# Moving the beta addition from the last node pass into the first-layer node pass, and the table sums of the last node pass from GpSimd to VectorE

A Trainium2 kernel in raw Bass, reviewed for correctness before it was run.

## The reference

~~~python
import numpy as np
import jax
import jax.numpy as jnp
def _softmax(x, axis=-1):
    return jax.nn.softmax(x, axis=axis)
def _gelu(x):
    return jax.nn.gelu(x, approximate=True)
def _silu(x):
    return jax.nn.silu(x)
def _sigmoid(x):
    return jax.nn.sigmoid(x)
def _layernorm(x, axis=-1, eps=1e-05):
    m = jnp.mean(x, axis=axis, keepdims=True)
    v = jnp.var(x, axis=axis, keepdims=True)
    return (x - m) / jnp.sqrt(v + eps)
def _scatter_add(tgt, idx, src, axis=0):
    return tgt.at[idx].add(src)
def _segment_sum(src, seg, n):
    return jax.ops.segment_sum(src, seg, n)
kernel_name = 'mk_gnn_preln_d2_gnn_r8_5cfd81'
def setup_inputs(seed: int=0):
    np.random.seed(seed)
    _w = jnp.asarray
    def _rec_inputs():
        import jax
        import jax.numpy as jnp
        _gk = jax.random.key(seed)
        x = -0.0003713 + 1 * jax.random.normal(jax.random.fold_in(_gk, 1), (6250, 128), jnp.float32)
        _s = jax.random.randint(jax.random.fold_in(_gk, 2), (100000,), 0, 6250, jnp.int32)
        _d = jax.random.randint(jax.random.fold_in(_gk, 3), (100000,), 0, 6250, jnp.int32)
        _loop = jnp.arange(6250, dtype=jnp.int32)
        src = jnp.concatenate([_s, _d, _loop])
        dst = jnp.concatenate([_d, _s, _loop])
        _o = jnp.argsort(dst, stable=True)
        src = src[_o]
        dst = dst[_o]
        edge_attr_128 = -2.25437e-05 + 0.999858 * jax.random.normal(jax.random.fold_in(_gk, 11), (206250, 128), jnp.float32)
        edge_weight = jax.random.uniform(jax.random.fold_in(_gk, 14), (206250,), jnp.float32, 0.0, 0.999999)
        return (x, src, dst, edge_attr_128, edge_weight)
    x, src, dst, edge_attr_128, edge_weight = _rec_inputs()
    def _L0_gnn_setup():
        import jax, jax.numpy as jnp
        import numpy as np
        N = 12500
        E = 200000
        F = 128
        U = 128
        key = jax.random.key(seed)
        k1, k2, k3, k4 = jax.random.split(key, 4)
        x = jax.random.normal(k1, (N, F), dtype=jnp.float32)
        edge_index = jax.random.randint(k2, (2, E), 0, N, dtype=jnp.int32)
        edge_weight = jax.random.uniform(k3, (E,), dtype=jnp.float32)
        glorot = (2.0 / (F + U)) ** 0.5
        kernel = jax.random.normal(k4, (F, U), dtype=jnp.float32) * glorot
        bias = jnp.zeros((U,), dtype=jnp.float32)
        return {'x': x, 'edge_index': edge_index, 'edge_weight': edge_weight, 'kernel': kernel, 'bias': bias}
    _L0_gnn_all = _L0_gnn_setup()
    _L0_gnn_in = {k: v for k, v in _L0_gnn_all.items() if k in ('kernel', 'bias')}
    del _L0_gnn_all
    def _L1_gnn_setup():
        import jax, jax.numpy as jnp
        import numpy as np
        N_NODES = 6250
        N_EDGES = 62500
        D = 128
        LEAKY_SLOPE = 0.01
        LN_EPS = 1e-05
        AGG_EPS = 1e-07
        key = jax.random.key(seed)
        ks = jax.random.split(key, 6)
        scale = 1.0 / np.sqrt(2 * D)
        return {'H': jax.random.normal(ks[0], (N_NODES, D), dtype=jnp.float32), 'E': jax.random.normal(ks[1], (N_EDGES, D), dtype=jnp.float32), 'ht': jax.random.randint(ks[2], (N_EDGES, 2), 0, N_NODES, dtype=jnp.int32), 'W_fwd': jax.random.normal(ks[3], (2 * D, D), dtype=jnp.float32) * scale, 'b_fwd': jnp.zeros((D,), dtype=jnp.float32), 'W_back': jax.random.normal(ks[4], (2 * D, D), dtype=jnp.float32) * scale, 'b_back': jnp.zeros((D,), dtype=jnp.float32), 'gamma': jnp.ones((D,), dtype=jnp.float32), 'beta': jnp.zeros((D,), dtype=jnp.float32)}
    _L1_gnn_all = _L1_gnn_setup()
    _L1_gnn_in = {k: v for k, v in _L1_gnn_all.items() if k in ('W_fwd', 'b_fwd', 'W_back', 'b_back', 'gamma', 'beta')}
    del _L1_gnn_all
    return {'x': x, 'src': src, 'dst': dst, 'edge_attr_128': edge_attr_128, 'edge_weight': edge_weight, 'L0_gnn_kernel': _L0_gnn_in['kernel'], 'L0_gnn_bias': _L0_gnn_in['bias'], 'L1_gnn_W_fwd': _L1_gnn_in['W_fwd'], 'L1_gnn_b_fwd': _L1_gnn_in['b_fwd'], 'L1_gnn_W_back': _L1_gnn_in['W_back'], 'L1_gnn_b_back': _L1_gnn_in['b_back'], 'L1_gnn_gamma': _L1_gnn_in['gamma'], 'L1_gnn_beta': _L1_gnn_in['beta']}
def reference(x, src, dst, edge_attr_128, edge_weight, L0_gnn_kernel, L0_gnn_bias, L1_gnn_W_fwd, L1_gnn_b_fwd, L1_gnn_W_back, L1_gnn_b_back, L1_gnn_gamma, L1_gnn_beta):
    import jax
    import jax.numpy as jnp
    def _L0_gnn_ref(x, edge_index, edge_weight, kernel, bias):
        import jax, jax.numpy as jnp
        import numpy as np
        N = 12500
        E = 200000
        F = 128
        U = 128
        num_nodes = x.shape[0]
        row, col = (edge_index[0], edge_index[1])
        loop_idx = jnp.arange(num_nodes, dtype=edge_index.dtype)
        row = jnp.concatenate([row, loop_idx])
        col = jnp.concatenate([col, loop_idx])
        w = jnp.concatenate([edge_weight, jnp.ones((num_nodes,), dtype=edge_weight.dtype)])
        deg = jax.ops.segment_sum(w, row, num_segments=num_nodes)
        dinv = jnp.where(deg > 0, jax.lax.rsqrt(deg), 0.0)
        w_norm = dinv[row] * w * dinv[col]
        h = x @ kernel
        msg = w_norm[:, None] * h[col]
        out = jax.ops.segment_sum(msg, row, num_segments=num_nodes)
        return jax.nn.relu(out + bias)
    def _L1_gnn_ref(H, E, ht, W_fwd, b_fwd, W_back, b_back, gamma, beta):
        import jax, jax.numpy as jnp
        import numpy as np
        N_NODES = 6250
        N_EDGES = 62500
        D = 128
        LEAKY_SLOPE = 0.01
        LN_EPS = 1e-05
        AGG_EPS = 1e-07
        n = H.shape[0]
        heads = ht[:, 0]
        tails = ht[:, 1]
        msg_fwd = jnp.concatenate([H[heads], E], axis=1) @ W_fwd + b_fwd
        msg_back = jnp.concatenate([H[tails], E], axis=1) @ W_back + b_back
        msg_dst = jnp.concatenate([tails, heads])
        messages = jnp.concatenate([msg_fwd, msg_back], axis=0)
        agg = jax.ops.segment_sum(messages, msg_dst, num_segments=n)
        cnt = jax.ops.segment_sum(jnp.ones(msg_dst.shape, H.dtype), msg_dst, num_segments=n)
        agg = agg / (cnt[:, None] + AGG_EPS)
        x = jnp.where(agg >= 0, agg, LEAKY_SLOPE * agg) + H
        mu = jnp.mean(x, axis=-1, keepdims=True)
        var = jnp.mean(jnp.square(x - mu), axis=-1, keepdims=True)
        return gamma * (x - mu) * jax.lax.rsqrt(var + LN_EPS) + beta
    edge_index = jnp.stack([src, dst])
    edge_index_t = jnp.stack([src, dst], axis=1)
    h = jnp.maximum(_layernorm(x, axis=-1), 0.0)
    x = x + _L0_gnn_ref(h, edge_index, edge_weight, L0_gnn_kernel, L0_gnn_bias)
    h = jnp.maximum(_layernorm(x, axis=-1), 0.0)
    x = x + _L1_gnn_ref(h, edge_attr_128, edge_index_t, L1_gnn_W_fwd, L1_gnn_b_fwd, L1_gnn_W_back, L1_gnn_b_back, L1_gnn_gamma, L1_gnn_beta)
    return x
_drawn_inputs = setup_inputs
def setup_inputs(seed=0):
    import zlib
    import numpy as np
    out = dict(_drawn_inputs(seed))
    spreads = {'L0_gnn_bias': (0.0, 0.1),
     'L1_gnn_b_fwd': (0.0, 0.268),
     'L1_gnn_b_back': (0.0, 0.1),
     'L1_gnn_gamma': (1.0, 0.2),
     'L1_gnn_beta': (0.0, 0.1)}
    factors = {}
    for name, (base, spread) in spreads.items():
        noise = np.random.default_rng([zlib.crc32(name.encode()), seed]).standard_normal(out[name].shape)
        drawn = base * np.exp(spread * noise) if base else spread * noise
        out[name] = jnp.asarray(drawn.astype(out[name].dtype))
    for name, factor in factors.items():
        out[name] = (out[name] * factor).astype(out[name].dtype)
    return out
~~~

## The kernel before

This version passed the check below.

Parts that the change does not touch are left out, as marked.

~~~python
from contextlib import ExitStack
import numpy as np
import concourse.bass as bass
from concourse import mybir
F32 = mybir.dt.float32
BF16 = mybir.dt.bfloat16
I16 = mybir.dt.int16
I32 = mybir.dt.int32
ALU = mybir.AluOpType
ACT = mybir.ActivationFunctionType
AX_X = mybir.AxisListType.X
N = 6250
E = 206250
F = 128
P = 128
NP, NT = 128, 50
J = 8
GE = P * J
NG = 2 * -(-E // (2 * GE))
EP = NG * GE
FULL = E // GE
EC = EP // P
ROWFULL, ROWTAIL = divmod(E, EC)
TAILP, TAILJ = divmod(E - FULL * GE, J)
PADKEY = N
SPARE = N + 1
ROWS = 6400
REC = 4
K = 4
LN_EPS = 1e-5
AGG_EPS = 1e-7
SLOPE = 0.01
WJ = 2 * J
SLOTS = 64
STEP = 4
NEAR = 16 * -(-(E // STEP + 1) // 16)
TILES = ROWS // P
COARSE, FINE = 128, 16
HEADS = EP // (COARSE * FINE)
HEADS_W = 4 * -(-HEADS // 4)
BEYOND = 8192
HI = -(-N // P)
SUPER = TILES // 2
S0 = 12
DS = SUPER - S0
DST0 = S0 * 2 * P
GPI = 4
W = 64
LIGHT = (0, 1, 2, 2 * DS - 1)
G1 = GPI * 2 * DS - len(LIGHT)
NB = NG - G1
GL = 4
PG = 4
GL_LAST = NB - PG - GL * (SUPER - 1)
PAIRS = P
HH = 2 * HI
ROUND = 12582912.0
PAT = 128.0
WHOLE, OVER = divmod(N, NP)
# ... lines 60 to 64 left out
EDGE_CUTS = (slice(0, 112), slice(112, ROWFULL))
def semaphores(nc, ctx, prefix):
    taken = []
    def sem(name):
        taken.append(nc.alloc_semaphore(prefix + name))
# ... lines 70 to 77 left out
def setup_and_degrees(nc, d):
    with ExitStack() as ctx:
        sb = lambda name, shape, dt=F32: ctx.enter_context(nc.sbuf_tensor(name, shape, dt))
        sem = semaphores(nc, ctx, "setup_")
        CUT = 10
        GT = 10
        HJ = 4 * J
        LAST = EC // HJ
        GB = P // J
        BLOCKS = -(-NG // GB)
        FILL = 7
# ... lines 89 to 190 left out
        SECTIONS = ((1, 8, "search_rows"), (8, 11, "offsets"), (11, 15, "search_edges"), (15, 17, "deviations"), (17, 22, "places"), (22, LAST // 2, None))
        block = ctx.enter_context(nc.Block())
        @block.sync
        def _(sp):
# ... lines 195 to 228 left out
            for m, (table, t) in enumerate(((d.offset_rows, rows_t[:, 0, :, :]), (d.key_rows, rows_t[:, 1, :, :].bitcast(I16)))):
                rows = table.rearrange("(r q) -> r q", q=P)
                sp.wait_ge(edges_copied, (m + 1) * len(fills) // 2)
                sp.dma_start(rows[0:whole * P, :].rearrange("(b p) q -> p b q", p=P), t[:, 0:whole, :]).then_inc(stored, 16)
                sp.dma_start(rows[whole * P:NG * J, :], t[0:rows_in(whole), whole, :]).then_inc(stored, 16)
            piece = lambda t, r: t[:, r * GT:(r + 1) * GT, :]
            for r in range(NT // GT):
                sp.wait_ge(g_ready, r + 1)
                sp.dma_start(piece(nodes(d.g), r), piece(x, r)).then_inc(stored, 16)
            sp.wait_ge(stored, 16 * (4 + NT // GT))
            sp.wait_ge(rec_stored, 16)
            sp.wait_ge(near_stored, 32)
            sp.wait_ge(cleared, 16 * CUT * K)
        @block.gpsimd
        def _(pool):
            nc.gpsimd.memset(d.ident[:], 0.0).then_inc(ident_ready, 1)
            nc.gpsimd.memset(d.ones[:], 1.0).then_inc(iota_ready, 1)
            nc.gpsimd.iota(iota_i[:], pattern=[[1, P]], base=0, channel_multiplier=0).then_inc(iota_ready, 1)
            nc.gpsimd.iota(d.part_i[:], pattern=[[0, J]], base=0, channel_multiplier=1).then_inc(iota_ready, 1)
            nc.gpsimd.iota(node_i[:], pattern=[[P, TILES]], base=0, channel_multiplier=1).then_inc(iota_ready, 1)
            pool.wait_ge(ident_ready, 1)
            nc.gpsimd.affine_select(out=d.ident[:], in_=d.ident[:], compare_op=ALU.not_equal, fill=1.0, base=0,
                                    pattern=[[-1, P]], channel_multiplier=1).then_inc(ident_ready, 1)
            pool.wait_ge(ident_ready, 2)
            nc.gpsimd.memset(zeros[:], 0.0).then_inc(zeroed, 1)
            def fetch(to, table, rows, t, landed):
                nc.gpsimd.indirect_dma_start(out=to, out_offset=None, in_=table,
# ... lines 256 to 273 left out
            for t in range(T0, TILES):
                fetch(near_w[:, t - T0, :], d.near_w, row_i[:, 2, :], t, near_w_in)
            nc.gpsimd.memset(d.attr_sums[:], 0.0).then_inc(ident_ready, 1)
        @block.scalar
        def _(act):
# ... lines 279 to 287 left out
            act.wait_ge(var_ready, 1)
            nc.scalar.activation(stat[:, 2, :], stat[:, 1, :], ACT.Sqrt).then_inc(std_ready, 1)
            for n, (m, b0, b1) in enumerate(fills):
                act.wait_ge(edges_turned, n + 1)
# ... lines 292 to 295 left out
                last.then_inc(edges_copied, 1)
            act.wait_ge(scale_ready, 1)
            for t in range(NT):
                nc.scalar.activation(x[:, t, :], x[:, t, :], ACT.Relu, bias=stat[:, 0, t:t + 1], scale=stat[:, 1, t:t + 1]).then_inc(normed, 1)
            for n, (t0, t1) in enumerate(batches):
                for m, kept in enumerate((d.lo, d.hi)):
                    act.wait_ge(places_turned, 2 * n + m + 1)
                    nc.scalar.copy(kept[:, t0:t1, :].rearrange("p t q -> p (t q)"), place_bank[2 * m + n % 2][:, 0:(t1 - t0) * P]).then_inc(places_copied, 1)
            act.wait_ge(var_ready, 2)
            nc.scalar.activation(stat[:, 2, :], deg[:], ACT.Sqrt).then_inc(std_ready, 1)
            for n, (t0, t1) in enumerate(w_batches):
                cols = slice(0, (t1 - t0) * P)
# ... lines 308 to 314 left out
        def _(dve):
# ... lines 316 to 410 left out
            def offsets():
# ... lines 412 to 414 left out
                nc.vector.tensor_copy(d.base_i[:], base_b[0:1, :])
                nc.vector.tensor_tensor(rel_f, dst_f, base_b[:].unsqueeze(2).to_broadcast([P, NG, J]), ALU.subtract).then_inc(rec_ready, 1)
                dve.wait_ge(rec_ready, 1)
                nc.vector.tensor_copy(flipped[:, 0, :].rearrange("p (g j) -> p g j", j=J), rel_f)
# ... lines 419 to 430 left out
            def deviations():
# ... lines 432 to 439 left out
                nc.vector.tensor_scalar(stat[:, 1, :], stat[:, 1, :], 1.0 / F, LN_EPS, ALU.mult, ALU.add).then_inc(var_ready, 1)
                dve.wait_ge(std_ready, 1)
                link(nc.vector.reciprocal(stat[:, 1, :], stat[:, 2, :]))
                nc.vector.tensor_tensor(stat[:, 0, :], stat[:, 0, :], stat[:, 1, :], ALU.mult).then_inc(scale_ready, 1)
            def places():
                place = d.iota[:, 0:SLOTS].unsqueeze(1).to_broadcast([P, TILES, SLOTS])
# ... lines 446 to 499 left out
            nc.vector.tensor_tensor(d.cnt[:], d.cnt_src[:], d.cnt_dst[:], ALU.add)
            dve.wait_ge(std_ready, 2)
            link(nc.vector.reciprocal(stat[:, 0, :], stat[:, 2, :]))
            link(nc.vector.tensor_tensor(d.dinv[:], stat[:, 0, :], has_edge[:], ALU.mult))
            dve.wait_ge(normed, NT)
            for r in range(NT // GT):
                part = x[:, r * GT:(r + 1) * GT, :]
                nc.vector.tensor_tensor(part, part, d.dinv[:, r * GT:(r + 1) * GT].unsqueeze(2).to_broadcast([NP, GT, F]), ALU.mult).then_inc(g_ready, 1)
            split_weights()
        @block.tensor
        def _(pe):
# ... lines 511 to 549 left out
            def chunks(i, h, first, last):
                pe.wait_ge(hot_ready, 2 * i + h + 1)
                count = EC - LAST * HJ if last else HJ
                for j in range(count):
                    done_with = nc.tensor.matmul(hist[:, 0:4 * NT], row_hot[:, h, j, :], col_w[:, h, j, :, :].rearrange("p s n -> p (s n)"),
                                                 start=first and j == 0, stop=last and j == count - 1)
                done_with.then_inc(hist_ready if last else hot_used, 1)
            pe.wait_ge(heads_in, 32)
            pe.wait_ge(iota_ready, 4)
# ... lines 559 to 570 left out
def dst_counts(nc, d):
    with ExitStack() as ctx:
        sb = lambda name, shape, dt=F32: ctx.enter_context(nc.sbuf_tensor("dc_" + name, shape, dt))
# ... lines 574 to 586 left out
        def _(pool):
            nc.gpsimd.memset(d.gcn_t[:], 0.0).then_inc(step, 1)
        @block.vector
        def _(dve):
# ... lines 591 to 626 left out
def first_layer(nc, d):
    with ExitStack() as ctx:
        sb = lambda nm, shape, dt=F32: ctx.enter_context(nc.sbuf_tensor("fl_" + nm, shape, dt))
        sem = semaphores(nc, ctx, "fl_")
        U = 4
        HP = PAIRS // 2
        HB = 4
        BLOCKS = -(-HI // HB)
        PB, QN = 4, 8
        BATCHES, GOES = HP // PB, HP // QN
# ... lines 637 to 741 left out
        def _(pool):
            def slot(i, kk, last):
                for gi in range(groups_in(i, kk)):
                    g, h = group(i, kk, gi), in_ring(i, kk, gi) % 2
                    for j in range(J):
# ... lines 747 to 751 left out
                        nc.gpsimd.indirect_dma_start(
                            out=d.tab_gcn[j % K], out_offset=bass.IndirectOffsetOnAxis(ap=to_i[:, in_ring(i, kk, gi), j:j + 1], axis=0),
                            in_=sums[:, h, j, :], in_offset=None, compute_op=ALU.add).then_inc(added[j % K], 16)
            nc.gpsimd.memset(d.gcn_t[:], 0.0).then_inc(gcn_zeroed, 1)
            loop(pool, slot)
            for k in range(K):
                pool.wait_ge(added[k], 16 * per_table * G1)
        @block.vector
        def _(dve):
# ... lines 761 to 764 left out
            def add_window(g):
# ... lines 766 to 768 left out
                at = bass.ds(base, P)
                nc.vector.tensor_tensor(d.attr_sums[:, at], d.attr_sums[:, at], win_bank[:, 0:P], ALU.add).then_inc(window_added, 1)
            def prepare(i, kk, gi, j, ahead):
                g, h = group(i, kk, gi), in_ring(i, kk, gi) % 2
# ... lines 773 to 936 left out
        def _(act):
# ... lines 938 to 957 left out
            def keep_pairs(k, kk, n):
# ... lines 959 to 961 left out
                to = mat[:, kk % 2, :, :, :].rearrange("p t b q -> p (t b) q")[:, :, n * PB:(n + 1) * PB]
                nc.scalar.copy(to, pair_bank[:, 0:PB * HH].rearrange("p (c k) -> p k c", c=PB)).then_inc(pair_copied, 1)
            make_pay(0, 0, 0, 0)
            def slot(i, kk, last):
# ... lines 966 to 982 left out
def edge_pass(nc, d, name, rows_from, row_at, key_row, tables, weighted=False, attr=False):
    width = tables[0].shape[1]
    key_lin = (d.src_key, d.dst_key)[key_row]
    with ExitStack() as ctx:
        sb = lambda nm, shape, dt=F32: ctx.enter_context(nc.sbuf_tensor(f"{name}_{nm}", shape, dt))
# ... lines 988 to 1002 left out
        B = 4
# ... lines 1004 to 1019 left out
        LAST = NG // 2 - 1
# ... lines 1021 to 1032 left out
        def _(sp):
            def half(i, h, first):
# ... lines 1035 to 1051 left out
                if attr and isinstance(g, int) and g == FULL:
                    at = g * GE + TAILP * J
                    sp.dma_start(flat(attrs[0:TAILP]), d.edge_attr[g * GE:at, :].rearrange("(p j) f -> p (j f)", j=J)).then_inc(attr_in[h], 16)
                    sp.dma_start(attrs[TAILP:TAILP + 1, h, 0:TAILJ, :].rearrange("p j f -> p (j f)"),
                                 d.edge_attr[at:E, :].rearrange("(p j) f -> p (j f)", p=1)).then_inc(tail_in, 16)
            loop(sp, half)
        @block.gpsimd
# ... lines 1059 to 1098 left out
        def _(dve):
            def half(i, h, first):
# ... lines 1101 to 1107 left out
                dve.wait_ge(key_in[h], 16 * (i + 1))
                nc.vector.tensor_tensor(same[:, h, :, :], by_chunk(key_b), shifted[:].unsqueeze(2).to_broadcast([P, J, P]), ALU.is_equal).then_inc(same_ready, 1)
                dve.wait_ge(same_ready, g + 1)
                nc.vector.tensor_tensor(earlier[:], same[:, h, :, :], d.before_me[:].unsqueeze(1).to_broadcast([P, J, P]), ALU.mult).then_inc(step, 1)
                nc.vector.tensor_tensor(to_f[:], d.spare[:], rec[:, h, key_row, :], ALU.subtract)
                dve.wait_ge(step, 6 * g + 2)
                nc.vector.reduce_sum(before[:], earlier[:], AX_X).then_inc(step, 1)
                dve.wait_ge(step, 6 * g + 3)
                nc.vector.tensor_scalar(before[:], before[:], 0.0, None, ALU.is_gt).then_inc(step, 1)
                dve.wait_ge(step, 6 * g + 4)
                nc.vector.tensor_tensor(to_f[:], to_f[:], before[:], ALU.mult).then_inc(step, 1)
                dve.wait_ge(step, 6 * g + 5)
                nc.vector.tensor_tensor(to_f[:], to_f[:], rec[:, h, key_row, :], ALU.add).then_inc(step, 1)
# ... lines 1121 to 1171 left out
def gcn_nodes(nc, d):
    with ExitStack() as ctx:
        sb = lambda name, shape, dt=F32: ctx.enter_context(nc.sbuf_tensor("n1_" + name, shape, dt))
        sem = semaphores(nc, ctx, "n1_")
        PT = 10
        PIECES = NT // PT
        PB = 2 * K
        acc = sb("acc", [NP, NT, F])
        part = sb("part", [NP, PB, PT, F])
        x = sb("x", [NP, NT, F])
        scaled = sb("scaled", [NP, 2, F])
        accT = sb("accT", [F, 2, NP])
        squares = sb("squares", [NP, 2, F])
        w = sb("w", [F, F])
        bias = sb("bias", [NP, F])
        stat = sb("stat", [NP, 3, NT])
        prod, turned = d.bank[5:7], (d.bank[4], d.bank[7])
        turned_at = lambda t: turned[t % 2][:, 0:NP]
        acc_in, x_in = ([sem(f"{n}{r}") for r in range(PIECES)] for n in ("acc_in", "x_in"))
        part_in = [sem(f"part_in{b}") for b in range(PB)]
        x_cleared, w_in, part_used, done = sem("x_cleared"), sem("w_in"), sem("part_used"), sem("done")
        turn_ready, accT_ready, prod_ready, prod_used = sem("turn_ready"), sem("accT_ready"), sem("prod_ready"), sem("prod_used")
        x1_ready, mean_ready, squared, var_ready = sem("x1_ready"), sem("mean_ready"), sem("squared"), sem("var_ready")
        std_ready, scale_ready, h_ready, stored = sem("std_ready"), sem("scale_ready"), sem("h_ready"), sem("stored")
        block = ctx.enter_context(nc.Block())
        piece = lambda t, r: t[:, r * PT:(r + 1) * PT, :]
        tiles_of = lambda r: range(r * PT, (r + 1) * PT)
        of = lambda r: slice(r * PT, (r + 1) * PT)
        @block.sync
        def _(sp):
            def load(r):
                sp.dma_start(piece(acc, r), piece(nodes(d.g), r)).then_inc(acc_in[r], 16)
                for k in range(K):
                    n = r * K + k
                    if n >= PB:
                        sp.wait_ge(part_used, n - PB + 1)
                    sp.dma_start(part[:, n % PB, :, :], piece(nodes(d.tab_gcn[k]), r)[:, :, 0:F]).then_inc(part_in[n % PB], 16)
                t0, t1 = r * PT, min((r + 1) * PT, WHOLE)
                if t1 == WHOLE:
                    sp.wait_ge(x_cleared, 1)
                    sp.dma_start(x[0:OVER, WHOLE, :], d.x[NP * WHOLE:N, :]).then_inc(x_in[r], 16)
                sp.dma_start(x[:, t0:t1, :], d.x[NP * t0:NP * t1, :].rearrange("(t p) f -> p t f", p=NP)).then_inc(x_in[r], 16)
            def store_x1(r):
                sp.wait_ge(x1_ready, PT * (r + 1))
                sp.dma_start(piece(nodes(d.x1), r), piece(x, r)).then_inc(stored, 16)
            def store_h1(r):
                sp.wait_ge(h_ready, PT * (r + 1))
                sp.dma_start(piece(nodes(d.h1), r), piece(acc, r)).then_inc(stored, 16)
            sp.dma_start(w[:], d.kernel).then_inc(w_in, 16)
            sp.dma_start(bias[:], d.bias.rearrange("(o f) -> o f", o=1).to_broadcast([NP, F])).then_inc(w_in, 16)
            load(0)
            load(1)
            for r in range(2, PIECES):
                load(r)
                store_x1(r - 2)
                if r >= 3:
                    store_h1(r - 3)
            store_h1(PIECES - 3)
            store_x1(PIECES - 2)
            store_h1(PIECES - 2)
            store_x1(PIECES - 1)
            store_h1(PIECES - 1)
            sp.wait_ge(stored, 16 * 2 * PIECES)
        @block.vector
        def _(dve):
            count = [0]
            def link(ins):
                count[0] += 1
                ins.then_inc(done, 1)
                dve.wait_ge(done, count[0])
            def add_up(r):
                dve.wait_ge(acc_in[r], 16)
                for n in range(r * K, (r + 1) * K):
                    dve.wait_ge(part_in[n % PB], 16 * (n // PB + 1))
                    nc.vector.tensor_tensor(piece(acc, r), piece(acc, r), part[:, n % PB, :, :], ALU.add).then_inc(part_used, 1)
                    dve.wait_ge(part_used, n + 1)
            def products(r):
                dve.wait_ge(x_in[r], 16 * (2 if r == PIECES - 1 else 1))
                for t in tiles_of(r):
                    if t % PT == 0:
# ... lines 1252 to 1261 left out
                    nc.vector.scalar_tensor_tensor(x[:, t, :], scaled[:, t % 2, :], 0.0, x[:, t, :], ALU.max, ALU.add,
                                                   accum_out=stat[:, 0, t:t + 1]).then_inc(x1_ready, 1)
                dve.wait_ge(x1_ready, PT * (r + 1))
                nc.vector.tensor_scalar(stat[:, 0, of(r)], stat[:, 0, of(r)], -1.0 / F, None, ALU.mult).then_inc(mean_ready, 1)
            def deviations(r):
                dve.wait_ge(squared, PT * (r + 1))
                nc.vector.tensor_scalar(stat[:, 1, of(r)], stat[:, 1, of(r)], 1.0 / F, LN_EPS, ALU.mult, ALU.add).then_inc(var_ready, 1)
                dve.wait_ge(std_ready, r + 1)
                dve.wait_ge(mean_ready, r + 1)
                link(nc.vector.reciprocal(stat[:, 1, of(r)], stat[:, 2, of(r)]))
                nc.vector.tensor_tensor(stat[:, 0, of(r)], stat[:, 0, of(r)], stat[:, 1, of(r)], ALU.mult).then_inc(scale_ready, 1)
            nc.vector.memset(x[:, WHOLE:, :], 0.0).then_inc(x_cleared, 1)
            for r in range(PIECES):
# ... lines 1275 to 1300 left out
        def _(act):
# ... lines 1302 to 1313 left out
            def root(r):
                act.wait_ge(var_ready, r + 1)
                nc.scalar.activation(stat[:, 2, of(r)], stat[:, 1, of(r)], ACT.Sqrt).then_inc(std_ready, 1)
            def bend(t):
                if t % PT == 0:
                    act.wait_ge(scale_ready, t // PT + 1)
                nc.scalar.activation(acc[:, t, :], x[:, t, :], ACT.Relu, bias=stat[:, 0, t:t + 1], scale=stat[:, 1, t:t + 1]).then_inc(h_ready, 1)
            for r in range(PIECES):
# ... lines 1322 to 1332 left out
def dense_sums(nc, d):
    with ExitStack() as ctx:
        sb = lambda nm, shape, dt=F32: ctx.enter_context(nc.sbuf_tensor("ds_" + nm, shape, dt))
        sem = semaphores(nc, ctx, "ds_")
        QN = WJ
        GOES = PAIRS // QN
        PB = 4
        BATCHES = PAIRS // PB
        PER_GO = QN // PB
        HB = 4
        BLOCKS = -(-HI // HB)
        CHUNK = 10
        CHUNKS = TILES // CHUNK
        U = 4
        RING = 4
        EARLY = RING - 1
# ... lines 1349 to 1377 left out
        B = len(pair_bank)
# ... lines 1379 to 1397 left out
        FIRST_GO = {1: 2, 2: 3, 4: 4, 5: 5, 6: 6, 8: 7}
        AHEAD_GO = {10: 0, 11: 1}
        TURN_AT = {0: (2, 3), **{b: (b + 3,) for b in range(1, BLOCKS - 3)}, BLOCKS - 3: (), BLOCKS - 2: (BLOCKS,), BLOCKS - 1: (BLOCKS + 1,)}
# ... lines 1401 to 1675 left out
        def _(act):
            def keep_counts(t, h, batch, first=False):
# ... lines 1678 to 1680 left out
                to = counts[:, h, :, :, :].rearrange("p t b q -> p (t b) q")[:, :, batch * PB:(batch + 1) * PB]
                nc.scalar.copy(to, pair_bank[batch % B][:, 0:PB * HH].rearrange("p (c k) -> p k c", c=PB)).then_inc(pair_copied, 1)
            def keep_sums(i, h, c):
                gi, j = divmod(c, J)
# ... lines 1685 to 1739 left out
def clear_tables(nc, tables):
    with ExitStack() as ctx:
        sem = semaphores(nc, ctx, "clear_")
        zeroed, cleared = sem("zeroed"), sem("cleared")
        CUT = 5
        zeros = ctx.enter_context(nc.sbuf_tensor("clear_zeros", [P, ROWS // P // CUT * 2 * F], F32))
        block = ctx.enter_context(nc.Block())
        @block.gpsimd
        def _(pool):
            nc.gpsimd.memset(zeros[:], 0.0).then_inc(zeroed, 1)
        @block.sync
        def _(sp):
# ... lines 1752 to 1757 left out
def turn_tables(nc, d, name, tables, outs):
    with ExitStack() as ctx:
        sb = lambda nm, shape, dt=F32: ctx.enter_context(nc.sbuf_tensor(f"{name}_{nm}", shape, dt))
        sem = semaphores(nc, ctx, name + "_")
        M = len(outs)
# ... lines 1763 to 1770 left out
        def _(sp):
            def block_of_rows(b):
                at = bass.ds(b * P, P)
                for k in range(K):
                    sp.dma_start(part[:, k, :], tables[k][at, 0:M * F]).then_inc(loaded, 16)
                sp.wait_ge(folded, M * (b + 1))
                sp.sem_inc(store_turns, 1)
                for m, out in enumerate(outs):
                    sp.dma_start(out[:, at], stage[:, m, :]).then_inc(stored, 16)
            block_of_rows(0)
            with sp.Fori(1, ROWS // P) as b:
                block_of_rows(b)
            sp.wait_ge(stored, 16 * M * (ROWS // P))
        @block.vector
        def _(dve):
            with dve.Fori(0, ROWS // P) as b:
                dve.wait_ge(loaded, 16 * K * (b + 1))
                nc.vector.reduce_sum(total[:], part[:].rearrange("p k f -> p f k"), AX_X).then_inc(added, 1)
        @block.tensor
        def _(pe):
# ... lines 1791 to 1796 left out
        def _(act):
            def keep(b, first):
                act.wait_ge(turned, b + 1)
                if not first:
                    act.wait_ge(stored, 16 * M * b)
                for m in range(M):
                    nc.scalar.copy(stage[:, m, :], turn[m][:, 0:P]).then_inc(folded, 1)
# ... lines 1804 to 1816 left out
def last_nodes(nc, d):
    with ExitStack() as ctx:
        sb = lambda name, shape, dt=F32: ctx.enter_context(nc.sbuf_tensor("n2_" + name, shape, dt))
        sem = semaphores(nc, ctx, "n2_")
        PT = 10
        PIECES = NT // PT
        ADDS = K - 1
        PB = 2 * ADDS
# ... lines 1825 to 1827 left out
        row_sums = sb("row_sums", [F, ROWS])
        H1_RING, X1_RING = 3, 4
        h1 = sb("h1", [NP, H1_RING, PT, F])
        x1 = sb("x1", [NP, X1_RING, PT, F])
        count_rows = sb("count_rows", [P, ROWS])
        count_t = sb("count_t", [NT, 2, P])
        bias_rows = sb("bias_rows", [P, F])
        turn_sb = sb("turn_sb", [F, 2, NP])
        w = sb("w", [F, 4, F])
        per_feature = sb("per_feature", [NP, 2, F])
        leaky = sb("leaky", [NP, 2, F])
        squares = sb("squares", [NP, 2, F])
        stat = sb("stat", [NP, 3, NT])
        per_count = sb("per_count", [NP, NT])
        agg = d.src_attr
        turned, prod, count_bank = d.bank[0:2], d.bank[2:5], d.bank[5]
        B = len(prod)
        w_in, bias_in, done = sem("w_in"), sem("bias_in"), sem("done")
        row_in, h1_in, x1_in = ([sem(f"{n}{r}") for r in range(PIECES)] for n in ("row_in", "h1_in", "x1_in"))
        acc_in, part_in = [sem(f"acc_in{r}") for r in range(PIECES)], [sem(f"part_in{b}") for b in range(PB)]
        first_added, later_added = sem("first_added"), sem("later_added")
        counts_turned, counts_copied, counts_in, rows_zeroed = sem("counts_turned"), sem("counts_copied"), sem("counts_in"), sem("rows_zeroed")
        turn_ready, turn_copied = sem("turn_ready"), sem("turn_copied")
        prod_ready, prod_used = sem("prod_ready"), sem("prod_used")
        leaky_ready, sum_ready, mean_ready, squared, var_ready = sem("leaky_ready"), sem("sum_ready"), sem("mean_ready"), sem("squared"), sem("var_ready")
        std_ready, scale_ready, normed, beta_added = sem("std_ready"), sem("scale_ready"), sem("normed"), sem("beta_added")
        scaled, out_ready, stored = sem("scaled"), sem("out_ready"), sem("stored")
        block = ctx.enter_context(nc.Block())
        piece = lambda t, r: t[:, r * PT:(r + 1) * PT, :]
        tiles_of = lambda r: range(r * PT, (r + 1) * PT)
        TAIL = 5
        @block.sync
        def _(sp):
            def load_tables(r):
                sp.dma_start(piece(d.src_attr, r), piece(d.table(0), r)).then_inc(acc_in[r], 16)
                for k in range(1, K):
                    n = r * ADDS + k - 1
                    if n >= PB:
                        before = n - PB + 1
                        if before <= ADDS:
                            sp.wait_ge(first_added, before)
                        else:
                            sp.wait_ge(later_added, before - ADDS)
                    sp.dma_start(part[n % PB], piece(d.table(k), r)).then_inc(part_in[n % PB], 16)
            def load(r):
                sp.dma_start(row_sums[:, r * PT * P:(r + 1) * PT * P], d.row_t[:, r * PT * P:(r + 1) * PT * P]).then_inc(row_in[r], 16)
                at_least(sp, sum_ready, PT * (r - H1_RING + 1))
                sp.dma_start(h1[:, r % H1_RING, :, :], piece(nodes(d.h1), r)).then_inc(h1_in[r], 16)
                at_least(sp, out_ready, r - X1_RING + 1)
                sp.dma_start(x1[:, r % X1_RING, :, :], piece(nodes(d.x1), r)).then_inc(x1_in[r], 16)
            load_tables(0)
            for m, a in enumerate((d.w_back[F:2 * F, :], d.w_back[0:F, :], d.w_fwd[F:2 * F, :], d.w_fwd[0:F, :])):
                sp.dma_start(w[:, m, :], a).then_inc(w_in, 16)
            load(0)
            for m, a in enumerate((d.gamma, d.beta)):
                sp.dma_start(per_feature[:, m, :], a.rearrange("(o f) -> o f", o=1).to_broadcast([NP, F])).then_inc(bias_in, 16)
            for r in range(1, PIECES):
                load_tables(r)
                load(r)
            for r in range(PIECES):
                sp.wait_ge(out_ready, r + 1)
                t0, t1 = r * PT, min((r + 1) * PT, WHOLE)
                sp.dma_start(d.out[NP * t0:NP * t1, :].rearrange("(t p) f -> p t f", p=NP), agg[:, t0:t1, :]).then_inc(stored, 16)
            sp.dma_start(d.out[NP * WHOLE:N, :], agg[0:OVER, WHOLE, :]).then_inc(stored, 16)
            sp.wait_ge(stored, 16 * (PIECES + 1))
        @block.gpsimd
        def _(pool):
            nc.gpsimd.memset(count_rows[:, ROWS // 2:], 0.0).then_inc(rows_zeroed, 1)
            def add_tables(r):
                pool.wait_ge(acc_in[r], 16)
                for n in range(r * ADDS, (r + 1) * ADDS):
                    pool.wait_ge(part_in[n % PB], 16 * (n // PB + 1))
                    nc.gpsimd.tensor_tensor(piece(d.src_attr, r), piece(d.src_attr, r), part[n % PB], ALU.add).then_inc(later_added, 1)
                    pool.wait_ge(later_added, n - ADDS + 1)
            for r in range(PIECES):
                if r + 1 < PIECES:
                    add_tables(r + 1)
                if r == 0:
                    pool.wait_ge(bias_in, 32)
                pool.wait_ge(x1_in[r], 16)
                nc.gpsimd.tensor_tensor(x1[:, r % X1_RING, :, :], x1[:, r % X1_RING, :, :], per_feature[:, 1, :].unsqueeze(1).to_broadcast([NP, PT, F]), ALU.add).then_inc(beta_added, 1)
        @block.vector
        def _(dve):
            count = [0]
            def link(ins):
                count[0] += 1
                ins.then_inc(done, 1)
                dve.wait_ge(done, count[0])
            def of(r):
                return slice(r * PT, (r + 1) * PT)
            def by_count(t):
# ... lines 1919 to 1921 left out
                out = prod[t % B][0:NP, 0:F]
                nc.vector.tensor_scalar(agg[:, t, :], out, per_count[:, t:t + 1], None, ALU.mult).then_inc(prod_used, 1)
            def bend(t):
                if not 0 <= t < NT:
                    return
                dve.wait_ge(prod_used, t + 1)
                at_least(dve, sum_ready, t - 1)
                nc.vector.scalar_tensor_tensor(leaky[:, t % 2, :], agg[:, t, :], SLOPE, agg[:, t, :], ALU.mult, ALU.max).then_inc(leaky_ready, 1)
            def add_up(t):
                if t < 0:
# ... lines 1932 to 1941 left out
                dve.wait_ge(squared, PT * (r + 1))
                nc.vector.tensor_scalar(stat[:, 1, of(r)], stat[:, 1, of(r)], 1.0 / F, LN_EPS, ALU.mult, ALU.add).then_inc(var_ready, 1)
            def scale(r):
                dve.wait_ge(std_ready, r + 1)
                dve.wait_ge(mean_ready, r + 1)
                link(nc.vector.reciprocal(stat[:, 1, of(r)], stat[:, 2, of(r)]))
                nc.vector.tensor_tensor(stat[:, 0, of(r)], stat[:, 0, of(r)], stat[:, 1, of(r)], ALU.mult).then_inc(scale_ready, 1)
            def finish(r):
                dve.wait_ge(normed, PT * (r + 1) - (TAIL if r == PIECES - 1 else 0))
                nc.vector.tensor_tensor(piece(agg, r), piece(agg, r), per_feature[:, 0, :].unsqueeze(1).to_broadcast([NP, PT, F]), ALU.mult).then_inc(scaled, 1)
                dve.wait_ge(scaled, r + 1)
                dve.wait_ge(beta_added, r + 1)
                nc.vector.tensor_tensor(piece(agg, r), piece(agg, r), x1[:, r % X1_RING, :, :], ALU.add).then_inc(out_ready, 1)
            nc.vector.memset(bias_rows[:], 0.0).then_inc(rows_zeroed, 1)
            nc.vector.memset(count_rows[:, 0:ROWS // 2], 0.0).then_inc(rows_zeroed, 1)
            link(nc.vector.tensor_scalar(per_count[:], d.cnt[:], AGG_EPS, None, ALU.add))
            link(nc.vector.reciprocal(per_count[:], per_count[:]))
            dve.wait_ge(acc_in[0], 16)
            for n in range(ADDS):
                dve.wait_ge(part_in[n], 16)
                nc.vector.tensor_tensor(piece(d.src_attr, 0), piece(d.src_attr, 0), part[n], ALU.add).then_inc(first_added, 1)
                dve.wait_ge(first_added, n + 1)
            dve.wait_ge(bias_in, 32)
            for t in range(NT + 2):
                by_count(t)
                bend(t - 1)
                add_up(t - 2)
                r, at = divmod(t, PT)
                if at == 1 and r > 0:
                    mean(r - 1)
                if at == 1 and r > 1:
                    finish(r - 2)
                if at == 6 and r > 0:
                    variance(r - 1)
                if at == 7 and r > 0:
                    scale(r - 1)
            last = PIECES - 1
            variance(last)
            scale(last)
            dve.wait_ge(scale_ready, PIECES)
            for t in tiles_of(last)[PT - TAIL:]:
                here = nc.vector.tensor_scalar(agg[:, t, :], agg[:, t, :], stat[:, 1, t:t + 1], stat[:, 0, t:t + 1], ALU.mult, ALU.add)
            link(here)
            finish(last)
        @block.tensor
        def _(pe):
            def turn(t):
                if t >= NT:
                    return
                if t == 0:
                    pe.wait_ge(first_added, ADDS)
                elif t % PT == 0:
                    pe.wait_ge(later_added, ADDS * (t // PT))
                if t >= 2:
                    pe.wait_ge(turn_copied, t - 1)
                nc.tensor.transpose(turned[t % 2][:, 0:NP], d.src_attr[:, t, :], d.ident[0:NP, 0:NP]).then_inc(turn_ready, 1)
            for m, a in enumerate((d.cnt_src, d.cnt_dst)):
                last = nc.tensor.transpose(count_bank[0:NT, m * P:(m + 1) * P], a[:], d.ident[:])
            last.then_inc(counts_turned, 1)
            turn(0)
            pe.wait_ge(w_in, 16 * 4)
            for t in range(NT):
# ... lines 2004 to 2018 left out
        def _(act):
# ... lines 2020 to 2026 left out
            def root(r):
                act.wait_ge(var_ready, r + 1)
                nc.scalar.activation(stat[:, 2, r * PT:(r + 1) * PT], stat[:, 1, r * PT:(r + 1) * PT], ACT.Sqrt).then_inc(std_ready, 1)
            def norm(t):
                if t % PT == 0:
                    act.wait_ge(scale_ready, t // PT + 1)
                nc.scalar.activation(agg[:, t, :], agg[:, t, :], ACT.Identity, bias=stat[:, 0, t:t + 1], scale=stat[:, 1, t:t + 1]).then_inc(normed, 1)
            act.wait_ge(counts_turned, 1)
            nc.scalar.copy(count_t[:].rearrange("t m p -> t (m p)"), count_bank[0:NT, 0:2 * P]).then_inc(counts_copied, 1)
# ... lines 2036 to 2059 left out
def program(nc, d):
    dram = lambda name, shape, dt=F32: nc.dram_tensor(name, shape, dt).ap()
# ... lines 2062 to 2074 left out
    with ExitStack() as ctx:
        sb = lambda name, shape, dt=F32: ctx.enter_context(nc.sbuf_tensor(name, shape, dt))
# ... lines 2077 to 2092 left out
        d.bank = [ctx.enter_context(nc.psum_tensor(f"bank{b}", [P, 512], F32)) for b in range(8)]
        d.attr_sums = sb("attr_sums", [F, ROWS])
        d.attr_by_dst = d.attr_sums
        with ExitStack() as inner:
            d.w_places = inner.enter_context(nc.sbuf_tensor("w_places", [P, 3, DS, PAIRS], BF16))
            setup_and_degrees(nc, d)
            d.gcn_t = inner.enter_context(nc.sbuf_tensor("gcn_t", [F, ROWS], F32))
# ... lines 2100 to 2106 left out
        with ExitStack() as inner:
            wide = lambda name, shape: inner.enter_context(nc.sbuf_tensor(name, shape, F32))
# ... lines 2109 to 2123 left out
INPUTS = {"x": "x", "src": "src", "dst": "dst", "edge_attr_128": "edge_attr", "edge_weight": "w", "L0_gnn_kernel": "kernel",
          "L0_gnn_bias": "bias", "L1_gnn_W_fwd": "w_fwd", "L1_gnn_b_fwd": "b_fwd", "L1_gnn_W_back": "w_back",
          "L1_gnn_b_back": "b_back", "L1_gnn_gamma": "gamma", "L1_gnn_beta": "beta"}
def kernel(**inputs):
# ... lines 2128 to 2132 left out
    for name, short in INPUTS.items():
        a = np.ascontiguousarray(inputs[name])
        arrays[f"in_{name}"] = a
        d.__dict__[short] = nc.dram_tensor(f"in_{name}", a.shape, mybir.dt.from_np(a.dtype), kind="ExternalInput").ap()
    d.out = nc.dram_tensor("out", (N, F), F32, kind="ExternalOutput").ap()
# ... lines 2138 to 2140 left out
~~~

## The change

The change takes GpSimd elementwise work out of `last_nodes`. Beta is added to the residual once, in `gcn_nodes`, on the idle GpSimd engine: it writes `x + beta` into a two-slot buffer `x_beta`, and the stores to `d.x1` read from that buffer. In `last_nodes`, `finish` then adds the loaded `x1` directly. The sums of the `K` partial tables run on VectorE, spread over the tile loop one piece ahead and counted by a single semaphore, `table_added`.

~~~diff
--- before.py
+++ after.py
@@ -1182,14 +1182,17 @@
         scaled = sb("scaled", [NP, 2, F])
         accT = sb("accT", [F, 2, NP])
         squares = sb("squares", [NP, 2, F])
         w = sb("w", [F, F])
+        x_beta = sb("x_beta", [NP, 2, PT, F])
+        beta = sb("beta", [NP, F])
         bias = sb("bias", [NP, F])
         stat = sb("stat", [NP, 3, NT])
         prod, turned = d.bank[5:7], (d.bank[4], d.bank[7])
         turned_at = lambda t: turned[t % 2][:, 0:NP]
         acc_in, x_in = ([sem(f"{n}{r}") for r in range(PIECES)] for n in ("acc_in", "x_in"))
         part_in = [sem(f"part_in{b}") for b in range(PB)]
+        beta_in, beta_added, x1_stored = sem("beta_in"), sem("beta_added"), sem("x1_stored")
         x_cleared, w_in, part_used, done = sem("x_cleared"), sem("w_in"), sem("part_used"), sem("done")
         turn_ready, accT_ready, prod_ready, prod_used = sem("turn_ready"), sem("accT_ready"), sem("prod_ready"), sem("prod_used")
         x1_ready, mean_ready, squared, var_ready = sem("x1_ready"), sem("mean_ready"), sem("squared"), sem("var_ready")
         std_ready, scale_ready, h_ready, stored = sem("std_ready"), sem("scale_ready"), sem("h_ready"), sem("stored")
@@ -1211,16 +1214,17 @@
                     sp.wait_ge(x_cleared, 1)
                     sp.dma_start(x[0:OVER, WHOLE, :], d.x[NP * WHOLE:N, :]).then_inc(x_in[r], 16)
                 sp.dma_start(x[:, t0:t1, :], d.x[NP * t0:NP * t1, :].rearrange("(t p) f -> p t f", p=NP)).then_inc(x_in[r], 16)
             def store_x1(r):
-                sp.wait_ge(x1_ready, PT * (r + 1))
-                sp.dma_start(piece(nodes(d.x1), r), piece(x, r)).then_inc(stored, 16)
+                sp.wait_ge(beta_added, r + 1)
+                sp.dma_start(piece(nodes(d.x1), r), x_beta[:, r % 2, :, :]).then_inc(x1_stored, 16)
             def store_h1(r):
                 sp.wait_ge(h_ready, PT * (r + 1))
                 sp.dma_start(piece(nodes(d.h1), r), piece(acc, r)).then_inc(stored, 16)
             sp.dma_start(w[:], d.kernel).then_inc(w_in, 16)
             sp.dma_start(bias[:], d.bias.rearrange("(o f) -> o f", o=1).to_broadcast([NP, F])).then_inc(w_in, 16)
             load(0)
+            sp.dma_start(beta[:], d.beta.rearrange("(o f) -> o f", o=1).to_broadcast([NP, F])).then_inc(beta_in, 16)
             load(1)
             for r in range(2, PIECES):
                 load(r)
                 store_x1(r - 2)
@@ -1230,9 +1234,18 @@
             store_x1(PIECES - 2)
             store_h1(PIECES - 2)
             store_x1(PIECES - 1)
             store_h1(PIECES - 1)
-            sp.wait_ge(stored, 16 * 2 * PIECES)
+            sp.wait_ge(stored, 16 * PIECES)
+            sp.wait_ge(x1_stored, 16 * PIECES)
+        @block.gpsimd
+        def _(pool):
+            pool.wait_ge(beta_in, 16)
+            for r in range(PIECES):
+                pool.wait_ge(x1_ready, PT * (r + 1))
+                if r >= 2:
+                    pool.wait_ge(x1_stored, 16 * (r - 1))
+                nc.gpsimd.tensor_tensor(x_beta[:, r % 2, :, :], piece(x, r), beta[:].unsqueeze(1).to_broadcast([NP, PT, F]), ALU.add).then_inc(beta_added, 1)
         @block.vector
         def _(dve):
             count = [0]
             def link(ins):
@@ -1833,9 +1846,9 @@
         count_t = sb("count_t", [NT, 2, P])
         bias_rows = sb("bias_rows", [P, F])
         turn_sb = sb("turn_sb", [F, 2, NP])
         w = sb("w", [F, 4, F])
-        per_feature = sb("per_feature", [NP, 2, F])
+        gamma = sb("gamma", [NP, F])
         leaky = sb("leaky", [NP, 2, F])
         squares = sb("squares", [NP, 2, F])
         stat = sb("stat", [NP, 3, NT])
         per_count = sb("per_count", [NP, NT])
@@ -1844,14 +1857,14 @@
         B = len(prod)
         w_in, bias_in, done = sem("w_in"), sem("bias_in"), sem("done")
         row_in, h1_in, x1_in = ([sem(f"{n}{r}") for r in range(PIECES)] for n in ("row_in", "h1_in", "x1_in"))
         acc_in, part_in = [sem(f"acc_in{r}") for r in range(PIECES)], [sem(f"part_in{b}") for b in range(PB)]
-        first_added, later_added = sem("first_added"), sem("later_added")
+        table_added = sem("table_added")
         counts_turned, counts_copied, counts_in, rows_zeroed = sem("counts_turned"), sem("counts_copied"), sem("counts_in"), sem("rows_zeroed")
         turn_ready, turn_copied = sem("turn_ready"), sem("turn_copied")
         prod_ready, prod_used = sem("prod_ready"), sem("prod_used")
         leaky_ready, sum_ready, mean_ready, squared, var_ready = sem("leaky_ready"), sem("sum_ready"), sem("mean_ready"), sem("squared"), sem("var_ready")
-        std_ready, scale_ready, normed, beta_added = sem("std_ready"), sem("scale_ready"), sem("normed"), sem("beta_added")
+        std_ready, scale_ready, normed = sem("std_ready"), sem("scale_ready"), sem("normed")
         scaled, out_ready, stored = sem("scaled"), sem("out_ready"), sem("stored")
         block = ctx.enter_context(nc.Block())
         piece = lambda t, r: t[:, r * PT:(r + 1) * PT, :]
         tiles_of = lambda r: range(r * PT, (r + 1) * PT)
@@ -1862,13 +1875,9 @@
                 sp.dma_start(piece(d.src_attr, r), piece(d.table(0), r)).then_inc(acc_in[r], 16)
                 for k in range(1, K):
                     n = r * ADDS + k - 1
                     if n >= PB:
-                        before = n - PB + 1
-                        if before <= ADDS:
-                            sp.wait_ge(first_added, before)
-                        else:
-                            sp.wait_ge(later_added, before - ADDS)
+                        sp.wait_ge(table_added, n - PB + 1)
                     sp.dma_start(part[n % PB], piece(d.table(k), r)).then_inc(part_in[n % PB], 16)
             def load(r):
                 sp.dma_start(row_sums[:, r * PT * P:(r + 1) * PT * P], d.row_t[:, r * PT * P:(r + 1) * PT * P]).then_inc(row_in[r], 16)
                 at_least(sp, sum_ready, PT * (r - H1_RING + 1))
@@ -1878,10 +1887,9 @@
             load_tables(0)
             for m, a in enumerate((d.w_back[F:2 * F, :], d.w_back[0:F, :], d.w_fwd[F:2 * F, :], d.w_fwd[0:F, :])):
                 sp.dma_start(w[:, m, :], a).then_inc(w_in, 16)
             load(0)
-            for m, a in enumerate((d.gamma, d.beta)):
-                sp.dma_start(per_feature[:, m, :], a.rearrange("(o f) -> o f", o=1).to_broadcast([NP, F])).then_inc(bias_in, 16)
+            sp.dma_start(gamma[:], d.gamma.rearrange("(o f) -> o f", o=1).to_broadcast([NP, F])).then_inc(bias_in, 16)
             for r in range(1, PIECES):
                 load_tables(r)
                 load(r)
             for r in range(PIECES):
@@ -1892,21 +1900,8 @@
             sp.wait_ge(stored, 16 * (PIECES + 1))
         @block.gpsimd
         def _(pool):
             nc.gpsimd.memset(count_rows[:, ROWS // 2:], 0.0).then_inc(rows_zeroed, 1)
-            def add_tables(r):
-                pool.wait_ge(acc_in[r], 16)
-                for n in range(r * ADDS, (r + 1) * ADDS):
-                    pool.wait_ge(part_in[n % PB], 16 * (n // PB + 1))
-                    nc.gpsimd.tensor_tensor(piece(d.src_attr, r), piece(d.src_attr, r), part[n % PB], ALU.add).then_inc(later_added, 1)
-                    pool.wait_ge(later_added, n - ADDS + 1)
-            for r in range(PIECES):
-                if r + 1 < PIECES:
-                    add_tables(r + 1)
-                if r == 0:
-                    pool.wait_ge(bias_in, 32)
-                pool.wait_ge(x1_in[r], 16)
-                nc.gpsimd.tensor_tensor(x1[:, r % X1_RING, :, :], x1[:, r % X1_RING, :, :], per_feature[:, 1, :].unsqueeze(1).to_broadcast([NP, PT, F]), ALU.add).then_inc(beta_added, 1)
         @block.vector
         def _(dve):
             count = [0]
             def link(ins):
@@ -1947,27 +1942,34 @@
                 link(nc.vector.reciprocal(stat[:, 1, of(r)], stat[:, 2, of(r)]))
                 nc.vector.tensor_tensor(stat[:, 0, of(r)], stat[:, 0, of(r)], stat[:, 1, of(r)], ALU.mult).then_inc(scale_ready, 1)
             def finish(r):
                 dve.wait_ge(normed, PT * (r + 1) - (TAIL if r == PIECES - 1 else 0))
-                nc.vector.tensor_tensor(piece(agg, r), piece(agg, r), per_feature[:, 0, :].unsqueeze(1).to_broadcast([NP, PT, F]), ALU.mult).then_inc(scaled, 1)
+                nc.vector.tensor_tensor(piece(agg, r), piece(agg, r), gamma[:].unsqueeze(1).to_broadcast([NP, PT, F]), ALU.mult).then_inc(scaled, 1)
                 dve.wait_ge(scaled, r + 1)
-                dve.wait_ge(beta_added, r + 1)
+                dve.wait_ge(x1_in[r], 16)
                 nc.vector.tensor_tensor(piece(agg, r), piece(agg, r), x1[:, r % X1_RING, :, :], ALU.add).then_inc(out_ready, 1)
             nc.vector.memset(bias_rows[:], 0.0).then_inc(rows_zeroed, 1)
             nc.vector.memset(count_rows[:, 0:ROWS // 2], 0.0).then_inc(rows_zeroed, 1)
             link(nc.vector.tensor_scalar(per_count[:], d.cnt[:], AGG_EPS, None, ALU.add))
             link(nc.vector.reciprocal(per_count[:], per_count[:]))
-            dve.wait_ge(acc_in[0], 16)
-            for n in range(ADDS):
-                dve.wait_ge(part_in[n], 16)
-                nc.vector.tensor_tensor(piece(d.src_attr, 0), piece(d.src_attr, 0), part[n], ALU.add).then_inc(first_added, 1)
-                dve.wait_ge(first_added, n + 1)
-            dve.wait_ge(bias_in, 32)
+            def add_table(r, k):
+                n = r * ADDS + k
+                if k == 0:
+                    dve.wait_ge(acc_in[r], 16)
+                dve.wait_ge(part_in[n % PB], 16 * (n // PB + 1))
+                if k > 0:
+                    dve.wait_ge(table_added, n)
+                nc.vector.tensor_tensor(piece(d.src_attr, r), piece(d.src_attr, r), part[n % PB], ALU.add).then_inc(table_added, 1)
+            for k in range(ADDS):
+                add_table(0, k)
+            dve.wait_ge(bias_in, 16)
             for t in range(NT + 2):
                 by_count(t)
                 bend(t - 1)
                 add_up(t - 2)
                 r, at = divmod(t, PT)
+                if 3 <= at < 3 + ADDS and r + 1 < PIECES:
+                    add_table(r + 1, at - 3)
                 if at == 1 and r > 0:
                     mean(r - 1)
                 if at == 1 and r > 1:
                     finish(r - 2)
@@ -1987,12 +1989,10 @@
         def _(pe):
             def turn(t):
                 if t >= NT:
                     return
-                if t == 0:
-                    pe.wait_ge(first_added, ADDS)
-                elif t % PT == 0:
-                    pe.wait_ge(later_added, ADDS * (t // PT))
+                if t % PT == 0:
+                    pe.wait_ge(table_added, ADDS * (t // PT + 1))
                 if t >= 2:
                     pe.wait_ge(turn_copied, t - 1)
                 nc.tensor.transpose(turned[t % 2][:, 0:NP], d.src_attr[:, t, :], d.ident[0:NP, 0:NP]).then_inc(turn_ready, 1)
             for m, a in enumerate((d.cnt_src, d.cnt_dst)):
~~~

## The check

The check is the build for the chip, then a run in the instruction-level simulator with its race detector on. The run must end, and the outputs must be finite and agree with the reference within bounds. The ways it can end:

A. it passes
B. a data race: two accesses to the same memory (SBUF, PSUM or DRAM) that nothing orders, a PSUM bank conflict among them
C. a semaphore race: a wait that different increments can meet, or an increment or clear that is not ordered with a wait and can change what the wait sees
D. deadlock or hang: instructions wait on each other for ever, whether the build finds the cycle, the simulator stops, or the run times out
E. NaN or inf turns up in an output or on the way
F. wrong values: finite, but they differ from the reference by more than the check allows
G. a read of memory that was never written or still holds another tile's data, or an access out of bounds
H. the build refuses the kernel: no space, an operand or instruction that the hardware rules do not allow, or a check of the builder such as low-precision accumulation
I. the chip stops the program with an error

## The review, before the run

**Least trusted place: `x1_stored` and the reuse of `x_beta` in `gcn_nodes`.** GpSimd writes `x_beta[:, r % 2, :, :]` and `store_x1(r)` reads it by DMA. The forward direction is sound: `sp.wait_ge(beta_added, r + 1)` follows an in-order GpSimd counter.

The way back is `if r >= 2: pool.wait_ge(x1_stored, 16 * (r - 1))`. All five stores increment this one semaphore by 16.

At r = 2 the wait asks for 16 and means "store 0 has finished reading slot 0". By then GpSimd has already issued the adds for r = 0 and r = 1, so `beta_added` can reach 2 and SP may issue store 1.

Between the two stores SP runs only `load(3)`, whose waits are `part_used` 5 to 8. Nothing on SP waits for store 0 to complete, so stores 0 and 1 can both be in flight.

The Trainium skill's DMA page says a DMA's 16 arrives as separate increments from engines that finish independently. It also says two in-flight DMAs sharing a semaphore can fill a count before the first has landed, and that sharing a queue does not order completion.

So 16 can be met by parts of store 0 and store 1 while store 0 still reads slot 0. GpSimd then overwrites that slot. The same holds at r = 3 (wait 32, stores 0 to 2 possible) and at r = 4 (wait 48, stores 0 to 3 possible).

The surrounding code avoids this pattern: `acc_in` and `x_in` have one semaphore per piece and `part_in` one per slot. The old `stored` was awaited only at its full total. A semaphore per `x_beta` slot would close the gap.

**Rest of `gcn_nodes`.**
- `piece(x, r)` is complete at `x1_ready >= PT * (r + 1)`, and VectorE raises that in order. ScalarE's `bend` only reads `x`, so there is no write conflict.
- `beta` is read after `beta_in` 16, which has one DMA.
- No deadlock: GpSimd at r needs store r−2, which SP issues after `load(r)`. That load's waits depend on earlier VectorE adds only.
- Final totals: `stored` reaches 80 from five h1 stores and `x1_stored` 80 from five x1 stores.
- Space: `x_beta` is 10,240 bytes and `beta` 512 bytes per partition, on top of about 97 KiB of local tensors. The resident tensors are not all shown, but this should fit.

**`last_nodes`.**
- `add_table` counts n = 3r + k, 15 increments in all. `wait_ge(table_added, n)` for k > 0 orders each read-modify-write after the previous one.
- For k = 0 the piece is fresh and is guarded by `acc_in[r]`.
- `part` slots: SP waits `table_added >= n - 5` before reloading slot n % 6, which is exactly the add that used it. `part_in` therefore has one load in flight per slot.
- `turn(t)` waits 3(t // 10 + 1). Piece r + 1 is added at tiles 3 to 5 of piece r, before PE can need it to make progress.
- SP: `load_tables(3)` needs `table_added` up to 6, reached at t = 5. `load(3)` needs `sum_ready` 10, reached at t = 11. `load_tables(4)` needs 9, reached at t = 15, well before t = 33. No cycle.
- `finish(r)` now waits `x1_in[r]`. Reloading ring slot 0 waits `out_ready` 1, so the earlier read is over.
- `bias_in` drops to 16, matching the single gamma load. `rows_zeroed` still gets three increments.

**Numerics and legality.** `h1` is still formed from `x` without beta, so the second layer is unchanged. The output stays gamma·norm + (x1 + beta), which differs from the reference only in rounding. The GpSimd broadcast add has the same form as the one removed.

Chances: A 13%, B 11%, C 69%, D 2%, E 1%, F 2%, G 1%, H 1%, I 0%.

Forecast: C

## The result

The version failed with a semaphore race.

~~~text
SemaphoreRace: Pool (I-13348) waits for semaphore $120 n1_x1_stored >= 16, which can be met by SP (I-13296) (incremented it to 16) and also by SP (I-13308) (incremented it to 32): on hardware the wait may pass after either.
~~~

## The repair

A later version passed the same check. Against the failing version:

~~~diff
--- before.py
+++ after.py
@@ -1185,19 +1185,19 @@
         w = sb("w", [F, F])
         x_beta = sb("x_beta", [NP, 2, PT, F])
         beta = sb("beta", [NP, F])
         bias = sb("bias", [NP, F])
         stat = sb("stat", [NP, 3, NT])
         prod, turned = d.bank[5:7], (d.bank[4], d.bank[7])
         turned_at = lambda t: turned[t % 2][:, 0:NP]
         acc_in, x_in = ([sem(f"{n}{r}") for r in range(PIECES)] for n in ("acc_in", "x_in"))
         part_in = [sem(f"part_in{b}") for b in range(PB)]
-        beta_in, beta_added, x1_stored = sem("beta_in"), sem("beta_added"), sem("x1_stored")
+        beta_in, beta_added, x1_stored = sem("beta_in"), sem("beta_added"), [sem(f"x1_stored{b}") for b in range(2)]
         x_cleared, w_in, part_used, done = sem("x_cleared"), sem("w_in"), sem("part_used"), sem("done")
         turn_ready, accT_ready, prod_ready, prod_used = sem("turn_ready"), sem("accT_ready"), sem("prod_ready"), sem("prod_used")
         x1_ready, mean_ready, squared, var_ready = sem("x1_ready"), sem("mean_ready"), sem("squared"), sem("var_ready")
         std_ready, scale_ready, h_ready, stored = sem("std_ready"), sem("scale_ready"), sem("h_ready"), sem("stored")
         block = ctx.enter_context(nc.Block())
         piece = lambda t, r: t[:, r * PT:(r + 1) * PT, :]
         tiles_of = lambda r: range(r * PT, (r + 1) * PT)
         of = lambda r: slice(r * PT, (r + 1) * PT)
         @block.sync
@@ -1210,19 +1210,19 @@
                         sp.wait_ge(part_used, n - PB + 1)
                     sp.dma_start(part[:, n % PB, :, :], piece(nodes(d.tab_gcn[k]), r)[:, :, 0:F]).then_inc(part_in[n % PB], 16)
                 t0, t1 = r * PT, min((r + 1) * PT, WHOLE)
                 if t1 == WHOLE:
                     sp.wait_ge(x_cleared, 1)
                     sp.dma_start(x[0:OVER, WHOLE, :], d.x[NP * WHOLE:N, :]).then_inc(x_in[r], 16)
                 sp.dma_start(x[:, t0:t1, :], d.x[NP * t0:NP * t1, :].rearrange("(t p) f -> p t f", p=NP)).then_inc(x_in[r], 16)
             def store_x1(r):
                 sp.wait_ge(beta_added, r + 1)
-                sp.dma_start(piece(nodes(d.x1), r), x_beta[:, r % 2, :, :]).then_inc(x1_stored, 16)
+                sp.dma_start(piece(nodes(d.x1), r), x_beta[:, r % 2, :, :]).then_inc(x1_stored[r % 2], 16)
             def store_h1(r):
                 sp.wait_ge(h_ready, PT * (r + 1))
                 sp.dma_start(piece(nodes(d.h1), r), piece(acc, r)).then_inc(stored, 16)
             sp.dma_start(w[:], d.kernel).then_inc(w_in, 16)
             sp.dma_start(bias[:], d.bias.rearrange("(o f) -> o f", o=1).to_broadcast([NP, F])).then_inc(w_in, 16)
             load(0)
             sp.dma_start(beta[:], d.beta.rearrange("(o f) -> o f", o=1).to_broadcast([NP, F])).then_inc(beta_in, 16)
             load(1)
             for r in range(2, PIECES):
@@ -1230,26 +1230,27 @@
                 store_x1(r - 2)
                 if r >= 3:
                     store_h1(r - 3)
             store_h1(PIECES - 3)
             store_x1(PIECES - 2)
             store_h1(PIECES - 2)
             store_x1(PIECES - 1)
             store_h1(PIECES - 1)
             sp.wait_ge(stored, 16 * PIECES)
-            sp.wait_ge(x1_stored, 16 * PIECES)
+            for b in range(2):
+                sp.wait_ge(x1_stored[b], 16 * len(range(b, PIECES, 2)))
         @block.gpsimd
         def _(pool):
             pool.wait_ge(beta_in, 16)
             for r in range(PIECES):
                 pool.wait_ge(x1_ready, PT * (r + 1))
                 if r >= 2:
-                    pool.wait_ge(x1_stored, 16 * (r - 1))
+                    pool.wait_ge(x1_stored[r % 2], 16 * (r // 2))
                 nc.gpsimd.tensor_tensor(x_beta[:, r % 2, :, :], piece(x, r), beta[:].unsqueeze(1).to_broadcast([NP, PT, F]), ALU.add).then_inc(beta_added, 1)
         @block.vector
         def _(dve):
             count = [0]
             def link(ins):
                 count[0] += 1
                 ins.then_inc(done, 1)
                 dve.wait_ge(done, count[0])
             def add_up(r):
~~~

## Why

**The fault.** In `gcn_nodes` all five stores of `x_beta` count on one semaphore:

`sp.dma_start(piece(nodes(d.x1), r), x_beta[:, r % 2, :, :]).then_inc(x1_stored, 16)`

GpSimd waits on that semaphore at partial counts before it reuses a slot:

`pool.wait_ge(x1_stored, 16 * (r - 1))`

The buffer has two slots, so the wait at r is meant to say that store r−2 has finished reading slot r % 2. A shared total cannot say which store supplied the count.

**How the message arises.** Only r = 2 gives 16 · (2 − 1) = 16, so the reported wait is that trip's.

1. GpSimd does the adds for r = 0 and r = 1 without a wait on `x1_stored`, so `beta_added` can reach 2 before the wait at r = 2.
2. `store_x1(0)` needs `beta_added` 1 and `store_x1(1)` needs 2. Both can therefore be issued before GpSimd passes its wait.
3. On SP, only `load(3)` stands between these two stores. It waits for `part_used` 5 to 8, which is about table buffers. No line makes SP wait for store 0 to finish.
4. The simulator saw one store raise the count to 16 and the next raise it to 32. Nothing orders those two completions, so the wait for 16 can be met by either. That is what the tool reports.

The waits at r = 3 (32, with stores 0 to 2 possibly issued) and r = 4 (48, with stores 0 to 3) have the same shape. The run printed one message only, so they are read from the code.

**The repair.** `x1_stored` becomes a list of two semaphores. The store increments `x1_stored[r % 2]` and the wait becomes:

`pool.wait_ge(x1_stored[r % 2], 16 * (r // 2))`

- r = 2 waits for 16 on semaphore 0. Store 2, the next user of that semaphore, needs `beta_added` 3, which comes only after this wait. Store 0 is the only possible source.
- r = 3 waits for 16 on semaphore 1. Store 3 needs `beta_added` 4, which comes after it, so the source is store 1.
- r = 4 waits for 32 on semaphore 0. Store 0 was already complete before store 2 could be issued, so the second 16 can only be store 2's. Store 4 needs `beta_added` 5.

At most one store per semaphore is in flight at any wait. This is a cure: the new wait proves that the slot's own reader is done. The message is not merely silenced.

The last edit replaces the wait for 80 with 48 on semaphore 0 (stores 0, 2, 4) and 32 on semaphore 1 (stores 1, 3). It follows from the split and was not itself a fault: the old wait for 80 needed every increment there was.

All lines of the repair belong to this fault. The move of the table sums in `last_nodes` is untouched by it, and the later version passed with that part as it was.

**Not settled.** The message concerns the semaphore only. No run shown reports an overwritten slot or wrong output values.

## On a chip

Unsafe by the documented rules; no chip run is shown, and how often the overlap would occur is not known. The Trainium skill's page "DMA: Bandwidth & Descriptors" says a DMA's increments arrive engine by engine, and that two DMAs in flight on one semaphore can fill a count before the first has landed, as observed on trn2. By the code, GpSimd could then overwrite slot 0 while store 0 still reads it, so rows of piece 2 could be stored in `d.x1` as rows of piece 0, with no error raised.

## The review in hindsight

The review named the semaphore, the trip and the two stores that the tool reported, and it chose the right letter.

The deciding step was to ask what SP had to wait for between store 0 and store 1: "Nothing on SP waits for store 0 to complete, so stores 0 and 1 can both be in flight." It counted `beta_added` up to 2 ahead of the wait at r = 2. It also checked that the waits in `load(3)` concern `part_used` only.

A second useful step was the comparison with the neighbouring code, where `acc_in` and `x_in` have one semaphore per piece and `part_in` one per slot. The remedy it proposed, a semaphore per `x_beta` slot, is the repair that passed.

Its account of `last_nodes` agrees with the repair, which leaves that function unchanged. Two small slips change nothing: the local tensors before the change come to 96,856 bytes, about 95 KiB and not 97, and `load(4)` also waits for `x_cleared`, which is a VectorE memset and not an add.

## What to carry to other kernels

When a change adds a ring buffer drained by DMA, list which DMAs can already be issued at each wait that frees a slot. If two of them can be unfinished at once and increment the awaited semaphore, a count short of what all of them add does not tell which one finished, even when both come from one engine in order. Give each slot its own semaphore, and check that the next DMA on it cannot be issued before the wait has passed. The wait for the full total at the end of SP's block was a different case, since it needed every increment there was.
